# Handing the freed row buffer from the DVE carry save to the gpsimd gathers in the edge passes

A Trainium2 kernel in raw Bass, reviewed for correctness before it was run.

## The reference

~~~python
import numpy as np
import jax
import jax.numpy as jnp
def _softmax(x, axis=-1):
    return jax.nn.softmax(x, axis=axis)
def _gelu(x):
    return jax.nn.gelu(x, approximate=True)
def _silu(x):
    return jax.nn.silu(x)
def _sigmoid(x):
    return jax.nn.sigmoid(x)
def _layernorm(x, axis=-1, eps=1e-05):
    m = jnp.mean(x, axis=axis, keepdims=True)
    v = jnp.var(x, axis=axis, keepdims=True)
    return (x - m) / jnp.sqrt(v + eps)
def _scatter_add(tgt, idx, src, axis=0):
    return tgt.at[idx].add(src)
def _segment_sum(src, seg, n):
    return jax.ops.segment_sum(src, seg, n)
kernel_name = 'mk_gnn_resnorm_d4_gnn_r8_227f29'
def setup_inputs(seed: int=0):
    np.random.seed(seed)
    _w = jnp.asarray
    def _rec_inputs():
        import jax
        import jax.numpy as jnp
        _gk = jax.random.key(seed)
        x = -0.000202 + 1 * jax.random.normal(jax.random.fold_in(_gk, 1), (12500, 64), jnp.float32)
        src = jax.random.randint(jax.random.fold_in(_gk, 2), (400000,), 0, 12500, jnp.int32)
        dst = jax.random.randint(jax.random.fold_in(_gk, 3), (400000,), 0, 12500, jnp.int32)
        _o = jnp.argsort(dst, stable=True)
        src = src[_o]
        dst = dst[_o]
        edge_attr_32 = 0.000189758 + 1.00013 * jax.random.normal(jax.random.fold_in(_gk, 11), (400000, 32), jnp.float32)
        edge_attr_64 = -6.74381e-05 + 0.999835 * jax.random.normal(jax.random.fold_in(_gk, 12), (400000, 64), jnp.float32)
        return (x, src, dst, edge_attr_32, edge_attr_64)
    x, src, dst, edge_attr_32, edge_attr_64 = _rec_inputs()
    def _L0_gnn_setup():
        import jax, jax.numpy as jnp
        import numpy as np
        N_NODES = 12500
        N_EDGES = 200000
        D_FEAT = 64
        key = jax.random.key(seed)
        k1, k2, k3 = jax.random.split(key, 3)
        h = jax.random.normal(k1, (N_NODES, D_FEAT), dtype=jnp.float32)
        src = jax.random.randint(k2, (N_EDGES,), 0, N_NODES, dtype=jnp.int32)
        dst = jax.random.randint(k3, (N_EDGES,), 0, N_NODES, dtype=jnp.int32)
        edge_index = jnp.stack([src, dst], axis=0)
        return {'h': h, 'edge_index': edge_index}
    _L0_gnn_all = _L0_gnn_setup()
    _L0_gnn_in = {k: v for k, v in _L0_gnn_all.items() if k in ()}
    del _L0_gnn_all
    def _L1_gnn_setup():
        import jax, jax.numpy as jnp
        import numpy as np
        N_NODES = 6250
        N_EDGES = 156250
        D_FEAT = 64
        key = jax.random.key(seed)
        k1, k2, k3 = jax.random.split(key, 3)
        x = jax.random.normal(k1, (N_NODES, D_FEAT), dtype=jnp.float32)
        edge_attr = jax.random.normal(k2, (N_EDGES, D_FEAT), dtype=jnp.float32)
        edge_index = jax.random.randint(k3, (2, N_EDGES), 0, N_NODES, dtype=jnp.int64)
        return {'x': x, 'edge_attr': edge_attr, 'edge_index': edge_index}
    _L1_gnn_all = _L1_gnn_setup()
    _L1_gnn_in = {k: v for k, v in _L1_gnn_all.items() if k in ()}
    del _L1_gnn_all
    def _L2_gnn_setup():
        import jax, jax.numpy as jnp
        import numpy as np
        N = 12500
        E = 200000
        D_IN = 64
        D_HID = 64
        D_OUT = 64
        def _gcn_norm(edge_index, num_nodes):
            loops = jnp.arange(num_nodes, dtype=edge_index.dtype)
            row = jnp.concatenate([edge_index[0], loops])
            col = jnp.concatenate([edge_index[1], loops])
            ones = jnp.ones(row.shape[0], dtype=jnp.float32)
            deg = jax.ops.segment_sum(ones, col, num_segments=num_nodes)
            dis = jnp.where(deg > 0, jax.lax.rsqrt(deg), 0.0)
            norm = dis[row] * dis[col]
            return (row, col, norm)
        def _gcn_conv(h, W, b, row, col, norm, num_nodes):
            h = h @ W.T
            msg = h[row] * norm[:, None]
            out = jax.ops.segment_sum(msg, col, num_segments=num_nodes)
            return out + b
        key = jax.random.key(seed)
        k_x, k_src, k_dst, k_w1, k_b1, k_w2, k_b2 = jax.random.split(key, 7)
        x = jax.random.normal(k_x, (N, D_IN), dtype=jnp.float32)
        src = jax.random.randint(k_src, (E,), 0, N, dtype=jnp.int64)
        dst = jax.random.randint(k_dst, (E,), 0, N, dtype=jnp.int64)
        edge_index = jnp.stack([src, dst], axis=0)
        s1 = 1.0 / np.sqrt(D_IN)
        s2 = 1.0 / np.sqrt(D_HID)
        W1 = jax.random.uniform(k_w1, (D_HID, D_IN), jnp.float32, -s1, s1)
        b1 = jax.random.uniform(k_b1, (D_HID,), jnp.float32, -s1, s1)
        W2 = jax.random.uniform(k_w2, (D_OUT, D_HID), jnp.float32, -s2, s2)
        b2 = jax.random.uniform(k_b2, (D_OUT,), jnp.float32, -s2, s2)
        return {'x': x, 'edge_index': edge_index, 'W1': W1, 'b1': b1, 'W2': W2, 'b2': b2}
    _L2_gnn_all = _L2_gnn_setup()
    _L2_gnn_in = {k: v for k, v in _L2_gnn_all.items() if k in ('W1', 'b1', 'W2', 'b2')}
    del _L2_gnn_all
    def _L3_gnn_setup():
        import jax, jax.numpy as jnp
        import numpy as np
        import math
        N_NODES = 6250
        N_EDGES = 200000
        DIM = 64
        HEADS = 8
        EDGE_DIM = 32
        def graph_softmax(src, index, num_segments):
            smax = jax.ops.segment_max(src, index, num_segments=num_segments)
            smax = jnp.where(jnp.isfinite(smax), smax, 0.0)
            e = jnp.exp(src - smax[index])
            ssum = jax.ops.segment_sum(e, index, num_segments=num_segments) + 1e-12
            return e / ssum[index]
        key = jax.random.key(seed)
        ks = jax.random.split(key, 12)
        s = 1.0 / math.sqrt(DIM)
        se = 1.0 / math.sqrt(EDGE_DIM)
        return {'x': jax.random.normal(ks[0], (N_NODES, DIM), jnp.float32), 'edge_index': jax.random.randint(ks[1], (2, N_EDGES), 0, N_NODES), 'edge_attr': jax.random.normal(ks[2], (N_EDGES, EDGE_DIM), jnp.float32), 'WQ': jax.random.normal(ks[3], (DIM, DIM), jnp.float32) * s, 'bQ': jnp.zeros((DIM,), jnp.float32), 'WK': jax.random.normal(ks[4], (DIM, DIM), jnp.float32) * s, 'bK': jnp.zeros((DIM,), jnp.float32), 'WV': jax.random.normal(ks[5], (DIM, DIM), jnp.float32) * s, 'bV': jnp.zeros((DIM,), jnp.float32), 'WO': jax.random.normal(ks[6], (DIM, DIM), jnp.float32) * s, 'bO': jnp.zeros((DIM,), jnp.float32), 'We1': jax.random.normal(ks[7], (EDGE_DIM, EDGE_DIM), jnp.float32) * se, 'be1': jnp.zeros((EDGE_DIM,), jnp.float32), 'We2': jax.random.normal(ks[8], (EDGE_DIM, HEADS), jnp.float32) * se, 'be2': jnp.zeros((HEADS,), jnp.float32)}
    _L3_gnn_all = _L3_gnn_setup()
    _L3_gnn_in = {k: v for k, v in _L3_gnn_all.items() if k in ('WQ', 'bQ', 'WK', 'bK', 'WV', 'bV', 'WO', 'bO', 'We1', 'be1', 'We2', 'be2')}
    del _L3_gnn_all
    return {'x': x, 'src': src, 'dst': dst, 'edge_attr_32': edge_attr_32, 'edge_attr_64': edge_attr_64, 'L2_gnn_W1': _L2_gnn_in['W1'], 'L2_gnn_b1': _L2_gnn_in['b1'], 'L2_gnn_W2': _L2_gnn_in['W2'], 'L2_gnn_b2': _L2_gnn_in['b2'], 'L3_gnn_WQ': _L3_gnn_in['WQ'], 'L3_gnn_bQ': _L3_gnn_in['bQ'], 'L3_gnn_WK': _L3_gnn_in['WK'], 'L3_gnn_bK': _L3_gnn_in['bK'], 'L3_gnn_WV': _L3_gnn_in['WV'], 'L3_gnn_bV': _L3_gnn_in['bV'], 'L3_gnn_WO': _L3_gnn_in['WO'], 'L3_gnn_bO': _L3_gnn_in['bO'], 'L3_gnn_We1': _L3_gnn_in['We1'], 'L3_gnn_be1': _L3_gnn_in['be1'], 'L3_gnn_We2': _L3_gnn_in['We2'], 'L3_gnn_be2': _L3_gnn_in['be2']}
def reference(x, src, dst, edge_attr_32, edge_attr_64, L2_gnn_W1, L2_gnn_b1, L2_gnn_W2, L2_gnn_b2, L3_gnn_WQ, L3_gnn_bQ, L3_gnn_WK, L3_gnn_bK, L3_gnn_WV, L3_gnn_bV, L3_gnn_WO, L3_gnn_bO, L3_gnn_We1, L3_gnn_be1, L3_gnn_We2, L3_gnn_be2):
    import jax
    import jax.numpy as jnp
    def _L0_gnn_ref(h, edge_index):
        import jax, jax.numpy as jnp
        import numpy as np
        N_NODES = 12500
        N_EDGES = 200000
        D_FEAT = 64
        src, dst = (edge_index[0], edge_index[1])
        msgs = h[src]
        agg = jax.ops.segment_max(msgs, dst, num_segments=N_NODES)
        return jnp.where(jnp.isneginf(agg), jnp.zeros_like(agg), agg)
    def _L1_gnn_ref(x, edge_attr, edge_index):
        import jax, jax.numpy as jnp
        import numpy as np
        N_NODES = 6250
        N_EDGES = 156250
        D_FEAT = 64
        src = edge_index[0]
        dst = edge_index[1]
        messages = x[src] + x[dst] + edge_attr
        out = jax.ops.segment_sum(messages, dst, num_segments=x.shape[0])
        return out
    def _L2_gnn_ref(x, edge_index, W1, b1, W2, b2):
        import jax, jax.numpy as jnp
        import numpy as np
        N = 12500
        E = 200000
        D_IN = 64
        D_HID = 64
        D_OUT = 64
        def _gcn_norm(edge_index, num_nodes):
            loops = jnp.arange(num_nodes, dtype=edge_index.dtype)
            row = jnp.concatenate([edge_index[0], loops])
            col = jnp.concatenate([edge_index[1], loops])
            ones = jnp.ones(row.shape[0], dtype=jnp.float32)
            deg = jax.ops.segment_sum(ones, col, num_segments=num_nodes)
            dis = jnp.where(deg > 0, jax.lax.rsqrt(deg), 0.0)
            norm = dis[row] * dis[col]
            return (row, col, norm)
        def _gcn_conv(h, W, b, row, col, norm, num_nodes):
            h = h @ W.T
            msg = h[row] * norm[:, None]
            out = jax.ops.segment_sum(msg, col, num_segments=num_nodes)
            return out + b
        num_nodes = x.shape[0]
        row, col, norm = _gcn_norm(edge_index, num_nodes)
        h = _gcn_conv(x, W1, b1, row, col, norm, num_nodes)
        h = jax.nn.relu(h)
        out = _gcn_conv(h, W2, b2, row, col, norm, num_nodes)
        return out
    def _L3_gnn_ref(x, edge_index, edge_attr, WQ, bQ, WK, bK, WV, bV, WO, bO, We1, be1, We2, be2):
        import jax, jax.numpy as jnp
        import numpy as np
        import math
        N_NODES = 6250
        N_EDGES = 200000
        DIM = 64
        HEADS = 8
        EDGE_DIM = 32
        def graph_softmax(src, index, num_segments):
            smax = jax.ops.segment_max(src, index, num_segments=num_segments)
            smax = jnp.where(jnp.isfinite(smax), smax, 0.0)
            e = jnp.exp(src - smax[index])
            ssum = jax.ops.segment_sum(e, index, num_segments=num_segments) + 1e-12
            return e / ssum[index]
        num_nodes = x.shape[0]
        d_k = DIM // HEADS
        i, j = (edge_index[0], edge_index[1])
        Q = (x @ WQ + bQ).reshape(num_nodes, HEADS, d_k)
        K = (x @ WK + bK).reshape(num_nodes, HEADS, d_k)
        V = (x @ WV + bV).reshape(num_nodes, HEADS, d_k)
        query = Q[j]
        key = K[i]
        value = V[i]
        h = jax.nn.silu(edge_attr @ We1 + be1)
        bias = h @ We2 + be2
        scores = jnp.sum(query * key, axis=-1) / math.sqrt(d_k) + bias
        alpha = graph_softmax(scores, j, num_nodes)
        weighted = (alpha[..., None] * value).reshape(-1, DIM)
        attn_out = jax.ops.segment_sum(weighted, j, num_segments=num_nodes)
        return attn_out @ WO + bO
    edge_index = jnp.stack([src, dst])
    x = _layernorm(x + _L0_gnn_ref(x, edge_index), axis=-1)
    x = _layernorm(x + _L1_gnn_ref(x, edge_attr_64, edge_index), axis=-1)
    x = _layernorm(x + _L2_gnn_ref(x, edge_index, L2_gnn_W1, L2_gnn_b1, L2_gnn_W2, L2_gnn_b2), axis=-1)
    x = _layernorm(x + _L3_gnn_ref(x, edge_index, edge_attr_32, L3_gnn_WQ, L3_gnn_bQ, L3_gnn_WK, L3_gnn_bK, L3_gnn_WV, L3_gnn_bV, L3_gnn_WO, L3_gnn_bO, L3_gnn_We1, L3_gnn_be1, L3_gnn_We2, L3_gnn_be2), axis=-1)
    return x
_drawn_inputs = setup_inputs
def setup_inputs(seed=0):
    import zlib
    import numpy as np
    out = dict(_drawn_inputs(seed))
    spreads = {'L3_gnn_bQ': (0.0, 0.287),
     'L3_gnn_bK': (0.0, 0.8),
     'L3_gnn_bV': (0.0, 0.1),
     'L3_gnn_bO': (0.0, 0.1),
     'L3_gnn_be1': (0.0, 0.8),
     'L3_gnn_be2': (0.0, 0.8)}
    factors = {'L2_gnn_W1': 3.29}
    for name, (base, spread) in spreads.items():
        noise = np.random.default_rng([zlib.crc32(name.encode()), seed]).standard_normal(out[name].shape)
        drawn = base * np.exp(spread * noise) if base else spread * noise
        out[name] = jnp.asarray(drawn.astype(out[name].dtype))
    for name, factor in factors.items():
        out[name] = (out[name] * factor).astype(out[name].dtype)
    return out
~~~

## The kernel before

This version passed the check below.

Parts that the change does not touch are left out, as marked.

~~~python
import concourse.bass as bass
from concourse import mybir
from contextlib import ExitStack
P = 128
def ring(eng, count, step):
    with eng.Fori(0, count // 2) as g:
        step(2 * g, 0, g)
        step(2 * g + 1, 1, g)
    if count % 2:
        step(count - 1, 0, count // 2)
def chunks(eng, count, step):
    with eng.Fori(0, count) as c:
        step(c)
class Chain:
    def __init__(self, eng, sem, base=0):
        self.eng, self.sem, self.base, self.n = eng, sem, base, 0
    def __call__(self, ins):
        self.n += 1
        ins.then_inc(self.sem, 1)
        self.eng.wait_ge(self.sem, self.base + self.n)
def build_gnn(nc, x, src, dst, ea32, ea64, W1, b1, W2, b2, WQ, bQ, WK, bK, WV, bV, WO, bO,
              We1, be1, We2, be2, out):
    F32, I32 = mybir.dt.float32, mybir.dt.int32
    ALU, ACT, AX = mybir.AluOpType, mybir.ActivationFunctionType, mybir.AxisListType
    N, F = x.shape
    E = src.shape[0]
    D32 = ea32.shape[1]
    H = be2.shape[0]
    DK = F // H
    EP = E // P
    T = 125
    NB = EP // T
    TS = 25
    NS = T // TS
    NT = -(-N // P)
    NPAD = NT * P
    LAST = N - (NT - 1) * P
    CT = 14
    NC = NT // CT
    DB = 625
    NR = E // DB
    G4 = P // D32
    MG = 16
    NG = -(-T // MG)
    JB = MG // G4
    HT = CT // 2
    W3 = F + 2 * H
    A3 = F + H
    BIG = 1.5e38
    LOW = 1.0e30
    EPS = 1e-5
    nc_ctx = ExitStack()
    with nc_ctx as ctx:
        def dram(name, shape, dt=F32):
            return nc.dram_tensor(name, shape, dt).ap()
        def sem(name):
            return ctx.enter_context(nc.semaphore(name))
# ... lines 58 to 71 left out
        def keep(name, shape, dt=F32):
            return ctx.enter_context(nc.sbuf_tensor(name, shape, dt))
# ... lines 74 to 90 left out
        carry = keep("carry", [P, F])
        carry_ea = keep("carry_ea", [P, F])
        carry_q = keep("carry_q", [P, F])
        blk_mask = keep("blk_mask", [P, 2, T])
# ... lines 95 to 117 left out
        AR = nc.sbuf_bytes_remaining // 4 // 16 * 16 - 64
# ... lines 119 to 176 left out
        bank = [ctx.enter_context(nc.psum_tensor(f"bank{i}", [P, 512], F32)) for i in range(8)]
# ... lines 178 to 185 left out
        s_ends = sem("s_ends")
        s_ends_bc = sem("s_ends_bc")
        s_samp_f = sem("s_samp_f")
        s_samp_bc = sem("s_samp_bc")
        s_chain = sem("s_chain")
        s_setup_done = sem("s_setup_done")
        s_level1 = sem("s_level1")
        s_found = [sem(f"s_found{i}") for i in range(2)]
        s_found_f = [sem(f"s_found_f{i}") for i in range(2)]
        s_found_used = [sem(f"s_found_used{i}") for i in range(2)]
        s_search = sem("s_search")
        s_first = sem("s_first")
        s_shift = sem("s_shift")
        s_shifted = sem("s_shifted")
        s_sqrt = sem("s_sqrt")
        s_nodes = sem("s_nodes")
        e_idx = [sem(f"edge_idx{i}") for i in range(2)]
        e_scanned = [sem(f"edge_scanned{i}") for i in range(2)]
        e_stored = [sem(f"edge_stored{i}") for i in range(2)]
        e_free = [sem(f"edge_free{i}") for i in range(2)]
        e_mask = sem("edge_mask")
        e_carry = sem("edge_carry_saved")
        e_all_stored = sem("edge_all_stored")
        e_table = sem("edge_table_stored")
        node_var = sem("node_var")
        node_std = sem("node_std")
        class Seam:
            def __init__(self, name):
                self.t = sem(f"{name}_seam_transposed")
                self.scan = sem(f"{name}_seam_scanned")
                self.back = sem(f"{name}_seam_back")
                self.row = sem(f"{name}_seam_row")
                self.sum = sem(f"{name}_seam_sum")
                self.put = sem(f"{name}_seam_put")
        edge_seam = Seam("edge")
        class EdgePass:
            def __init__(self, i, name, table, scan, maximum, rows):
                self.i, self.table, self.scan, self.maximum, self.rows = i, table, scan, maximum, rows
                self.v = [i * ((NB + 1) // 2), i * (NB // 2)]
                self.gathered = [sem(f"{name}_gathered{i}") for i in range(2)]
                self.mask0 = NB * (i + 1) if i else 0
                self.carry0 = i * (NB + 1)
        class NodeStage:
            def __init__(self, i, name, product=True):
                self.norm0 = NC * i
                self.got = [sem(f"{name}_got{i}") for i in range(2)]
                self.chain = sem(f"{name}_chain")
                self.rows = sem(f"{name}_rows")
                if product:
                    self.z = sem(f"{name}_z")
                    self.zt = sem(f"{name}_z_transposed")
                    self.ztc = sem(f"{name}_zt_copied")
                    self.mm = sem(f"{name}_product")
        p0 = EdgePass(0, "max", x, scan_max, True, rows0)
        p1 = EdgePass(1, "sum1", tab_x1, scan_x1, False, rows12)
        p2 = EdgePass(2, "sum2", tab_t2, scan_t2, False, rows12)
        p3 = EdgePass(3, "sum3", tab_t3, scan_t3, False, rows12)
        n0, n1 = NodeStage(0, "n0", False), NodeStage(1, "n1", False)
        n2, n3, n4 = NodeStage(2, "n2"), NodeStage(2, "n3"), NodeStage(3, "n4")
        ea_seam, a_seam = Seam("ea"), Seam("att")
        ea_loaded = [sem(f"ea_loaded{i}") for i in range(2)]
        ea_scanned = [sem(f"ea_scanned{i}") for i in range(2)]
        ea_stored = [sem(f"ea_stored{i}") for i in range(2)]
        ea_carry = sem("ea_carry")
        mlp_in = sem("mlp_in")
        mlp_stored = [sem(f"mlp_stored{i}") for i in range(2)]
        mlp_T = sem("mlp_T")
        mlp_Tc = sem("mlp_Tc")
        mlp_z = sem("mlp_z")
        mlp_a = sem("mlp_a")
        mlp_b = sem("mlp_b")
        mlp_bc = sem("mlp_bc")
        s_zero_edge = sem("s_zero_edge")
        s_zeros = sem("s_zeros")
        x_loaded = sem("x_loaded")
        x_pad = sem("x_pad")
        x3_loaded = sem("x3_loaded")
        x3_stored = sem("x3_stored")
        qkv_mm = sem("qkv_mm")
        qkv_copied = sem("qkv_copied")
        q_tab = sem("q_tab")
        q_scat = sem("q_scat")
        q_first = sem("q_first")
# ... lines 269 to 310 left out
        def _(sp):
# ... lines 312 to 319 left out
                    sp.dma_start(o[d, d], w).then_inc(s_wt, 16)
                for i, w in enumerate((WQ, WK, WV)):
                    a = h * 3 * F + i * F
                    sp.dma_start(wqkv_bd[d, a:a + F], w).then_inc(s_wt, 16)
                nw += 6
            for i in range(G4):
                d = slice(i * D32, (i + 1) * D32)
                sp.dma_start(we1_bd[d, d], We1).then_inc(s_wt, 16)
                sp.dma_start(we2_bd[d, i * H:(i + 1) * H], We2).then_inc(s_wt, 16)
                sp.dma_start(be1_col[d, :], be1.rearrange("(p o) -> p o", o=1)).then_inc(s_wt, 16)
                nw += 3
            for b, o, k in ((be2, be2_row, MG), (b1, b1_row, 8), (b2, b2_row, 8), (bO, bo_row, 8)):
                n = b.shape[0]
                sp.dma_start(o[:, :].rearrange("o (k n) -> o k n", k=k),
                             b.rearrange("(o k n) -> o k n", o=1, k=1).to_broadcast([1, k, n])).then_inc(s_wt, 16)
                nw += 1
            for i, b in enumerate((bQ, bK, bV)):
                o = bqkv_row[:, :].rearrange("o (k i n) -> o k i n", k=2, i=3)[:, :, i, :]
                sp.dma_start(o, b.rearrange("(o k n) -> o k n", o=1, k=1).to_broadcast([1, 2, F])).then_inc(s_wt, 16)
                nw += 1
            assert nw == n_weights
            def edge_pass(p, layer0=False, fill=False):
                for k in range(2):
                    sp.dma_start(idx_st[:, k, :], src_v[:, k * T:(k + 1) * T]).then_inc(e_idx[k], 16)
                    sp.sem_inc(e_free[k], 1)
                if layer0:
                    sp.wait_ge(s_setup_done, 1)
                    for k in range(2):
                        sp.dma_start(flat(eat[:, k]), ea64_v[:, k * T * F:(k + 1) * T * F]).then_inc(ea_loaded[k], 16)
                    sp.dma_start(ea_in, ea32_v[:, 0:T * D32]).then_inc(mlp_in, 16)
                if fill:
                    sp.wait_ge(s_zeros, 1)
                def step(k, b, n, more=2):
                    sp.wait_ge(p.gathered[b], (n + 1) * (16 * T))
                    if more > 1:
                        sp.dma_start(idx_st[:, b, :], src_v[:, bass.ds((k + 2) * T, T)]).then_inc(e_idx[b], 16)
                    if layer0:
                        sp.wait_ge(ea_scanned[b], n + 1)
                        sp.dma_start(scan_v(scan_ea)[:, bass.ds(k * (T * F), T * F)], flat(eat[:, b])).then_inc(ea_stored[b], 16)
                        sp.wait_ge(mlp_bc, (k + 1) * NG)
                        sp.dma_start(bias_v[:, bass.ds(k * (T * H), T * H)], bias_o[:, b]).then_inc(mlp_stored[b], 16)
                        if more > 0:
                            sp.dma_start(ea_in, ea32_v[:, bass.ds((k + 1) * (T * D32), T * D32)]).then_inc(mlp_in, 16)
                    sp.wait_ge(e_scanned[b], n + (p.v[b] + 1))
                    sp.dma_start(scan_v(p.scan)[:, bass.ds(k * (T * F), T * F)], flat(p.rows[:, b])).then_inc(e_stored[b], 16)
                    if fill:
                        sp.dma_start(q_edge_v[:, bass.ds(k * (T * F), T * F)], zeros_z).then_inc(s_zero_edge, 16)
                    if layer0:
                        sp.wait_ge(ea_stored[b], (n + 1) * 16)
                        sp.wait_ge(mlp_stored[b], (n + 1) * 16)
                        if more > 1:
                            sp.wait_ge(ea_carry, k + 2)
                            sp.dma_start(flat(eat[:, b]), ea64_v[:, bass.ds((k + 2) * (T * F), T * F)]).then_inc(ea_loaded[b], 16)
                    sp.wait_ge(e_stored[b], (n + (p.v[b] + 1)) * 16)
                    sp.wait_ge(e_carry, k + (p.carry0 + 2))
                    sp.sem_inc(e_free[b], 1)
                with sp.Fori(0, NB // 2 - 1) as g:
                    step(2 * g, 0, g)
                    step(2 * g + 1, 1, g)
                step(NB - 3, 0, NB // 2 - 1)
                step(NB - 2, 1, NB // 2 - 1, more=1)
                step(NB - 1, 0, NB // 2, more=0)
                if fill:
                    sp.wait_ge(s_zero_edge, 16 * NB)
                sp.sem_inc(e_all_stored, 1)
            def store_rows(s, done, table, rows):
                def step(c):
                    sp.wait_ge(s.rows, c + 1)
                    sp.dma_start(chunk(tiles(table), c), chunk(rows, c)).then_inc(done, 16)
                chunks(sp, NC, step)
            edge_pass(p0, layer0=True)
            sp.wait_ge(x_pad, 1)
            sp.dma_start(xcur[:, 0:NT - 1, :], x[0:(NT - 1) * P, :].rearrange("(t p) f -> p t f", p=P)).then_inc(x_loaded, 16)
            sp.dma_start(xcur[0:LAST, NT - 1, :], x[(NT - 1) * P:N, :]).then_inc(x_loaded, 16)
            store_rows(n0, e_table, tab_x1, xcur)
            edge_pass(p1, fill=True)
            store_rows(n1, e_table, tab_t2, tcur)
            edge_pass(p2)
            store_rows(n2, e_table, tab_t3, tcur)
            edge_pass(p3)
            def tables(c):
                sp.wait_ge(n3.rows, c + 1)
                sp.dma_start(chunk(tiles(tab_x3), c), chunk(xcur, c)).then_inc(x3_stored, 16)
                sp.wait_ge(qkv_copied, (c + 1) * HT)
                sp.dma_start(chunk(tiles(tab_kv), c), chunk(kv_o, c)).then_inc(q_tab, 16)
                sp.dma_start(chunk(tiles(tab_q), c), chunk(q_o, c)).then_inc(q_tab, 16)
            chunks(sp, NC, tables)
            sp.wait_ge(x3_stored, 16 * NC)
            sp.wait_ge(q_scat, 16 * NT)
            sp.wait_ge(q_first, 16)
            sp.dma_start(q_edge[0:E, :].rearrange("(p t) f -> p t f", p=P)[:, 0, :], seam_row[:, 0:F]).then_inc(q_first_put, 16)
            sp.wait_ge(q_first_put, 16)
            sp.wait_ge(q_tab, 2 * 16 * NC)
            sp.sem_inc(a_slot, 1)
            for k in range(2):
                sp.dma_start(idx_st[:, k, :], src_v[:, k * T:(k + 1) * T]).then_inc(a_idx[k], 16)
            sp.dma_start(flat(qf), q_edge_v[:, 0:T * F]).then_inc(a_q, 16)
            sp.dma_start(flat(bias_i), bias_v[:, 0:T * H]).then_inc(a_bias, 16)
            def att(k, b, n, more=2):
# ... lines 419 to 424 left out
                    sp.dma_start(flat(qf), q_edge_v[:, bass.ds((k + 1) * (T * F), T * F)]).then_inc(a_q, 16)
                    sp.dma_start(flat(bias_i), bias_v[:, bass.ds((k + 1) * (T * H), T * H)]).then_inc(a_bias, 16)
                sp.wait_ge(a_scan, k + 1)
                sp.dma_start(scan_v(scan_att)[:, bass.ds(k * (T * W3), T * W3)], flat(acc[:, 1:T + 1, :])).then_inc(a_stored, 16)
                sp.wait_ge(a_stored, (k + 1) * 16)
                sp.sem_inc(a_slot, 1)
            with sp.Fori(0, NB // 2 - 1) as g:
                att(2 * g, 0, g)
                att(2 * g + 1, 1, g)
            att(NB - 3, 0, NB // 2 - 1)
            att(NB - 2, 1, NB // 2 - 1, more=1)
            att(NB - 1, 0, NB // 2, more=0)
            sp.wait_ge(a_stored, 16 * NB)
            sp.sem_inc(a_all_stored, 1)
            sp.wait_ge(a_seam.put, 16)
            sp.dma_start(xcur, tiles(tab_x3)).then_inc(x3_loaded, 16)
            with sp.Fori(0, NC - 1) as c:
                sp.wait_ge(n4.rows, c + 1)
                sp.dma_start(out[bass.ds(c * (CT * P), CT * P), :].rearrange("(t p) f -> p t f", p=P), chunk(xcur, c)).then_inc(out_rows, 16)
            sp.wait_ge(n4.rows, NC)
            a = (NC - 1) * CT
            sp.dma_start(out[a * P:(NT - 1) * P, :].rearrange("(t p) f -> p t f", p=P), xcur[:, a:NT - 1, :]).then_inc(out_rows, 16)
            sp.dma_start(out[(NT - 1) * P:N, :], xcur[0:LAST, NT - 1, :]).then_inc(out_rows, 16)
            sp.wait_ge(out_rows, 16 * (NC + 1))
        @block.gpsimd
        def _(pool):
            def gather(dst_ap, table, idx):
                return pool.indirect_dma_start(dst_ap, None, table, bass.IndirectOffsetOnAxis(ap=idx, axis=0))
            def scatter(table, idx, src_ap):
                return pool.indirect_dma_start(table, bass.IndirectOffsetOnAxis(ap=idx, axis=0), src_ap, None)
            pool.memset(ident[:, :], 0.0).then_inc(s_ident, 1)
            pool.iota(node_id[:, :], [[P, NT]], base=0, channel_multiplier=1, allow_small_or_imprecise_dtypes=True).then_inc(s_iota, 1)
            pool.iota(small[:, 0:1], [[0, 1]], base=0, channel_multiplier=1, allow_small_or_imprecise_dtypes=True).then_inc(s_iota, 1)
            pool.wait_ge(s_ident, 1)
            pool.affine_select(out=ident[:, :], in_=ident[:, :], compare_op=ALU.not_equal, fill=1.0, base=0,
                               pattern=[[-1, P]], channel_multiplier=1).then_inc(s_ident, 1)
            pool.wait_ge(s_setup_done, 1)
            def edge_pass(p):
                def step(k, b, n):
                    pool.wait_ge(e_idx[b], (n + (p.v[b] + 1)) * 16)
                    pool.wait_ge(e_free[b], n + (p.v[b] + p.i + 1))
                    pool.sem_inc(pool_begun, 1)
                    for t in range(T):
                        gather(p.rows[:, b, t, :], p.table, idx_st[:, b, t:t + 1]).then_inc(p.gathered[b], 16)
                ring(pool, NB, step)
            def seam_fix(scan, sm, i=1, width=F):
                gather(seam_row[:, 0:W3 if width == A3 else F], scan, seam_idx[:, :]).then_inc(sm.row, 16)
                pool.wait_ge(sm.sum, i)
                scatter(scan, seam_idx[:, :], seam_row[:, 0:W3 if width == A3 else F]).then_inc(sm.put, 16)
                pool.wait_ge(sm.put, 16 * i)
            def node_rows(s, pieces):
                per = 16 * CT * len(pieces)
                for c in range(NC):
                    if c >= 2:
                        pool.wait_ge(s.got[c % 2], per * (c // 2))
                    for t in range(c * CT, (c + 1) * CT):
                        for rows, scan in pieces:
                            gather(rows[:, t, :], scan, end_idx[:, t:t + 1]).then_inc(s.got[c % 2], 16)
            edge_pass(p0)
            pool.wait_ge(e_all_stored, 1)
            pool.wait_ge(s_level1, 1)
            for c in range(NC):
                if c >= 2:
                    pool.wait_ge(s_found_f[c % 2], c // 2)
                for i in range(CT):
                    t = c * CT + i
                    gather(found[:, c % 2, i, :], dst_rows, blk_idx[:, t:t + 1]).then_inc(s_found[c % 2], 16)
            seam_fix(scan_max, edge_seam, 1)
            seam_fix(scan_ea, ea_seam)
            pool.wait_ge(s_nodes, 1)
            node_rows(n0, [(got64, scan_max)])
            pool.wait_ge(e_table, 1 * 16 * NC)
            edge_pass(p1)
            pool.wait_ge(e_all_stored, 2)
            seam_fix(scan_x1, edge_seam, 2)
            node_rows(n1, [(got64, scan_x1), (got_ea, scan_ea)])
            pool.wait_ge(e_table, 2 * 16 * NC)
            edge_pass(p2)
            pool.wait_ge(e_all_stored, 3)
            seam_fix(scan_t2, edge_seam, 3)
            node_rows(n2, [(got64, scan_t2)])
            pool.wait_ge(e_table, 3 * 16 * NC)
            edge_pass(p3)
            pool.wait_ge(e_all_stored, 4)
            seam_fix(scan_t3, edge_seam, 4)
            node_rows(n3, [(got64, scan_t3)])
            pool.wait_ge(s_zero_edge, 16 * NB)
            pool.wait_ge(qkv_copied, HT * NC)
            for t in range(NT):
# ... lines 514 to 518 left out
            def att(k, b, n):
                pool.wait_ge(a_idx[b], (n + 1) * 16)
                for u in range(NS):
                    pool.wait_ge(a_free[u], k + 1)
                    pool.sem_inc(pool_begun, 1)
                    for t in range(TS):
                        i = u * TS + t
                        gather(kv[:, u, t, :], tab_kv, idx_st[:, b, i:i + 1]).then_inc(a_kv[u], 16)
            ring(pool, NB, att)
            pool.wait_ge(a_all_stored, 1)
            seam_fix(scan_att, a_seam, 1, A3)
            node_rows(n4, [(got, scan_att)])
        @block.scalar
        def _(act):
# ... lines 533 to 540 left out
            def mlp(k, b, n):
                for q in range(NG):
# ... lines 543 to 550 left out
                    act.activation(bias_o[:, b, t0 * H:(t0 + MG) * H], bank[2][:, 0:MG * H], ACT.Copy).then_inc(mlp_bc, 1)
            ring(act, NB, mlp)
            def conv(c, b, n):
                act.wait_ge(s_found[b], (n + 1) * (16 * CT))
# ... lines 555 to 580 left out
            def att(k):
                for u in range(NS):
                    act.wait_ge(a_arg, k * NS + (u + 1))
                    act.activation(acc[:, 1 + u * TS:1 + (u + 1) * TS, F:A3], arg[:, 0], ACT.Exp)
                    act.activation(keepf[:, u * TS:(u + 1) * TS, :], arg[:, 1], ACT.Exp).then_inc(a_exp, 1)
            chunks(act, NB, att)
            act.wait_ge(a_dexp, 1)
            act.activation(seam_m[0:A3, 3:5, :], seam_m[0:A3, 3:5, :], ACT.Exp).then_inc(a_dexped, 1)
            act.wait_ge(a_dexp, 2)
            act.activation(seam_m[:, 6:8, 0:A3], seam_m[:, 6:8, 0:A3], ACT.Exp).then_inc(a_dexped, 1)
            def stage4(c):
                copies(n4, c + 1)
                std(n4, c)
            chunks(act, NC, stage4)
        @block.tensor
        def _(pe):
            pe.wait_ge(s_ident, 2)
            pe.wait_ge(s_wt, 16 * n_weights)
            for i, w in enumerate((w1_bd, w2_bd)):
                pe.transpose(bank[i][:, 0:P], w[:, :], ident[:, :]).then_inc(s_wt_T, 1)
            pe.wait_ge(s_samp_f, 1)
            pe.wait_ge(s_zeroed, 1)
            pe.matmul(bank[2][:, :], ones_row[:, :], samp_f[0:1, 0:512], start=True, stop=True)
            pe.matmul(bank[3][:, 0:NR - 512], ones_row[:, :], samp_f[0:1, 512:NR], start=True, stop=True).then_inc(s_samp_bc, 1)
            pe.wait_ge(s_ends, 1)
            for i in range(2):
                pe.matmul(bank[6 + i][:, 0:P], ends_bc[:, i, :], ident[:, :], start=True, stop=True).then_inc(s_ends_bc, 1)
            def mlp(k, b, n):
                for q in range(NG):
                    g = k * NG + q
                    t0 = min(q * MG, T - MG)
                    if q == 0:
                        pe.wait_ge(mlp_in, (k + 1) * 16)
                    for j in range(JB):
                        i = pe.transpose(bank[0][:, j * P:(j + 1) * P],
                                         ea_in[:, t0 * D32 + j * P:t0 * D32 + (j + 1) * P], ident[:, :])
                    i.then_inc(mlp_T, 1)
                    pe.wait_ge(mlp_Tc, g + 1)
                    pe.matmul(bank[1][:, :], we1_bd[:, :], ea_T, start=True, stop=True).then_inc(mlp_z, 1)
                    pe.wait_ge(mlp_a, g + 1)
                    pe.matmul(bank[2][:, 0:MG * H], ones_row[:, :], be2_row[:, :], start=True, stop=False)
                    for j in range(JB):
                        i = pe.matmul(bank[2][:, j * G4 * H:(j + 1) * G4 * H], mlp_h[:, j * P:(j + 1) * P], we2_bd[:, :],
                                      start=False, stop=j == JB - 1)
                    i.then_inc(mlp_b, 1)
                    pe.wait_ge(mlp_bc, g + 1)
            pe.wait_ge(s_wt_cp, 2)
            pe.wait_ge(s_samp_f, 3)
            ring(pe, NB, mlp)
            def seam_turn(sm, i, tails, ready, width=F):
                pe.wait_ge(ready, i * (NB + 1))
                pe.transpose(bank[6][0:width, 0:P], tails, ident[:, :]).then_inc(sm.t, 1)
                pe.wait_ge(sm.scan, i)
                pe.transpose(bank[7][:, 0:width], seam[0:width, 1, :], ident[0:width, 0:width]).then_inc(sm.back, 1)
            seam_turn(ea_seam, 1, carry_ea[:, :], ea_carry)
            pe.wait_ge(ea_back_read, 1)
            seam_turn(edge_seam, 1, carry[:, :], e_carry)
            pe.wait_ge(s_first, 1)
            pe.wait_ge(s_shift, 2)
            pe.matmul(bank[3][:, 0:NT], shift1, row_first[:, 0:NT], start=True, stop=False)
            pe.matmul(bank[3][:, 0:NT], shift2, row_first[:, 1:NT + 1], start=False, stop=True).then_inc(s_shifted, 1)
            def product(s, z, w, brow):
                pe.wait_ge(s.ztc, 2 * z)
                for h, (a, b) in enumerate(((0, 4), (4, HT))):
                    pe.matmul(bank[2 + h][:, 0:(b - a) * P], ones_row[:, :], brow[:, 0:(b - a) * P], start=True, stop=False)
                    for j in range(a, b):
                        i = pe.matmul(bank[2 + h][:, (j - a) * P:(j - a + 1) * P], zT[:, j * P:(j + 1) * P], w[:, :],
                                      start=False, stop=j == b - 1)
                i.then_inc(s.mm, 1)
            def turn(s, z, v):
                pe.wait_ge(s.z, z)
                for j in range(HT):
                    i = pe.transpose(bank[j // 4][:, (j % 4) * P:(j % 4 + 1) * P], v(j), ident[:, :])
                i.then_inc(s.zt, 1)
            def from_z(j):
                return flat(zc[:, 2 * j:2 * j + 2, :])
            def stage2(c):
                turn(n2, c + 1, from_z)
                product(n2, c + 1, w1_bd, b1_row)
            def stage3(c):
                turn(n3, 2 * c + 1, from_z)
                product(n3, 2 * c + 1, w2_bd, b2_row)
                turn(n3, 2 * c + 2, from_z)
                pe.wait_ge(n3.ztc, 4 * c + 4)
                for j in range(HT):
                    if j >= 4:
                        pe.wait_ge(qkv_copied, c * HT + (j - 3))
                    pe.matmul(bank[4 + j % 4][:, 0:6 * F], ones_row[:, :], bqkv_row[:, :], start=True, stop=False)
                    pe.matmul(bank[4 + j % 4][:, 0:6 * F], zT[:, j * P:(j + 1) * P], wqkv_bd[:, :], start=False, stop=True)\
                      .then_inc(qkv_mm, 1)
            def stage4(c):
                turn(n4, c + 1, from_z)
                product(n4, c + 1, wo_bd, bo_row)
            seam_turn(edge_seam, 2, carry[:, :], e_carry)
            seam_turn(edge_seam, 3, carry[:, :], e_carry)
            chunks(pe, NC, stage2)
            seam_turn(edge_seam, 4, carry[:, :], e_carry)
            chunks(pe, NC, stage3)
            pe.wait_ge(a_tail, 1)
# ... lines 680 to 686 left out
        def _(dve):
            ch = Chain(dve, s_chain)
            for w in (w1_bd, w2_bd, wo_bd, wqkv_bd, we1_bd, we2_bd, carry, carry_ea, carry_q):
                dve.memset(w[:, :], 0.0)
            dve.memset(blk_idx[:, :], 0)
# ... lines 692 to 697 left out
                ch(dve.tensor_copy(ends_bc[:, i, :], dst_f[:, c:c + 1].to_broadcast([P, P])))
            dve.sem_inc(s_ends, 1)
            dve.memset(inside[:, 0:1], 0.0)
            ch(dve.tensor_tensor(inside[:, 1:EP], dst_f[:, 1:EP], dst_f[:, 0:EP - 1], ALU.is_equal))
            ch(dve.tensor_scalar(junk, dst_f, dst_f[:, 0:1], 0.0, ALU.is_equal, ALU.add, accum_out=small[:, 1:2]))
            dve.wait_ge(s_iota, 2)
            ch(dve.tensor_scalar(small[:, 2:3], small[:, 0:1], float(EP), -1.0, ALU.mult, ALU.add))
            ch(dve.tensor_tensor(seam_idx[:, :], small[:, 2:3], small[:, 1:2], ALU.add))
            dve.wait_ge(s_ends_bc, 2)
            first, last = bank[6][:, 0:P], bank[7][:, 0:P]
            ch(dve.tensor_copy(ends_bc[:, 0, :], first))
            ch(dve.memset(same[:, 0:1], 0.0))
            ch(dve.tensor_tensor(same[:, 1:P], ends_bc[:, 0, 1:P], last[:, 0:P - 1], ALU.is_equal))
            ch(dve.memset(through[:, 0:1], 0.0))
            ch(dve.tensor_tensor(through[:, 1:P], ends_bc[:, 0, 0:P - 1], last[:, 0:P - 1], ALU.is_equal))
            ch(dve.tensor_tensor(through[:, :], through[:, :], same[:, :], ALU.mult))
            for a, b in ((same, same_neg), (through, through_neg)):
                ch(dve.tensor_scalar(b[:, :], a[:, :], 1.0, None, ALU.subtract))
            dve.wait_ge(s_samp_f, 3)
            with dve.Fori(0, NT) as t:
                dve.tensor_scalar(junk[:, 0:NR], samp_bc, node_id[:, bass.ds(t, 1)], 0.0, ALU.is_lt, ALU.add,
                                  accum_out=cnt[:, bass.ds(t, 1)]).then_inc(s_search, 1)
                dve.wait_ge(s_search, t + 1)
            ch(dve.tensor_scalar(blk_base[:, :], cnt[:, :], 1.0, 0.0, ALU.subtract, ALU.max))
            ch(dve.tensor_copy(blk_idx[:, :], blk_base[:, :]))
            ch(dve.tensor_scalar(blk_base[:, :], blk_base[:, :], float(DB), None, ALU.mult))
            dve.sem_inc(s_level1, 1)
            dve.sem_inc(s_setup_done, 1)
            def run_scan(p, buf, c, mask, chain, maximum):
                for f in range(F):
                    i = dve.tensor_tensor_scan(buf[:, :, f], mask, buf[:, :, f], c[:, f:f + 1],
                                               ALU.add if maximum else ALU.mult, ALU.max if maximum else ALU.add)
                return i
            def mask_of(k, out, low=None):
                m = inside[:, bass.ds(k * T, T)]
                if low is None:
                    return dve.tensor_scalar(out, m, 1.0, None, ALU.mult)
                return dve.tensor_scalar(out, m, 1.0, low, ALU.subtract, ALU.mult)
            def edge_pass(p, layer0=False):
                dve.sem_inc(e_carry, 1)
                if layer0:
                    dve.sem_inc(ea_carry, 1)
                def step(k, b, n):
                    if layer0:
                        mask_of(k, blk_mask[:, 1, :]).then_inc(e_mask, 1)
                        dve.wait_ge(e_mask, k * 2 + 1)
                        dve.wait_ge(ea_loaded[b], (n + 1) * 16)
                        dve.wait_ge(ea_carry, k + 1)
                        run_scan(p, eat[:, b], carry_ea, blk_mask[:, 1, :], None, False).then_inc(ea_scanned[b], 1)
                        dve.wait_ge(ea_scanned[b], n + 1)
                        dve.tensor_copy(carry_ea[:, :], eat[:, b, T - 1, :]).then_inc(ea_carry, 1)
                        mask_of(k, blk_mask[:, 0, :], BIG).then_inc(e_mask, 1)
                        dve.wait_ge(e_mask, k * 2 + 2)
                    else:
                        mask_of(k, blk_mask[:, 0, :]).then_inc(e_mask, 1)
                        dve.wait_ge(e_mask, k + (p.mask0 + 1))
                    dve.wait_ge(p.gathered[b], (n + 1) * (16 * T))
                    dve.wait_ge(e_carry, k + (p.carry0 + 1))
                    run_scan(p, p.rows[:, b], carry, blk_mask[:, 0, :], None, p.maximum).then_inc(e_scanned[b], 1)
                    dve.wait_ge(e_scanned[b], n + (p.v[b] + 1))
                    dve.tensor_copy(carry[:, :], p.rows[:, b, T - 1, :]).then_inc(e_carry, 1)
                ring(dve, NB, step)
            def seam_scan(sm, i, maximum):
                a, b = (same_neg, through_neg) if maximum else (same, through)
                ch(dve.memset(seam[:, 1, 0:1], -BIG if maximum else 0.0))
                dve.wait_ge(sm.t, i)
                if maximum:
                    ch(dve.tensor_scalar(seam[:, 0, :], a[:, :], BIG, None, ALU.mult))
                    ch(dve.tensor_scalar(seam[:, 2, :], b[:, :], BIG, None, ALU.mult))
                    ch(dve.tensor_tensor(seam[0:F, 0, 1:P], bank[6][0:F, 0:P - 1], seam[0:F, 0, 1:P], ALU.add))
                    ch(dve.tensor_tensor_scan(seam[0:F, 1, 1:P], seam[0:F, 2, 1:P], seam[0:F, 0, 1:P], -BIG, ALU.add, ALU.max))
                else:
                    ch(dve.tensor_tensor(seam[0:F, 0, 1:P], bank[6][0:F, 0:P - 1], a[0:F, 1:P], ALU.mult))
                    ch(dve.tensor_tensor_scan(seam[0:F, 1, 1:P], b[0:F, 1:P], seam[0:F, 0, 1:P], 0.0, ALU.mult, ALU.add))
                dve.sem_inc(sm.scan, 1)
            def seam_add(sm, i, maximum):
                dve.wait_ge(sm.back, i)
                dve.wait_ge(sm.row, 16 * i)
                dve.tensor_tensor(seam_row[:, 0:F], seam_row[:, 0:F], bank[7][:, 0:F],
                                  ALU.max if maximum else ALU.add).then_inc(sm.sum, 1)
            edge_pass(p0, layer0=True)
            for b in range(2):
                dve.sem_inc(s_found_used[b], 1)
# ... lines 781 to 796 left out
            dve.sem_inc(s_shift, 2)
            seam_scan(ea_seam, 1, False)
            dve.wait_ge(ea_seam.back, 1)
            ch(dve.tensor_copy(ln_a[:, 0, :], bank[7][:, 0:F]))
            dve.sem_inc(ea_back_read, 1)
            seam_scan(edge_seam, 1, True)
            seam_add(edge_seam, 1, True)
            dve.wait_ge(edge_seam.put, 16)
            dve.wait_ge(ea_seam.row, 16)
            dve.tensor_tensor(seam_row[:, 0:F], seam_row[:, 0:F], ln_a[:, 0, :], ALU.add).then_inc(ea_seam.sum, 1)
            dve.wait_ge(s_shifted, 1)
            ch(dve.tensor_tensor(deg[:, :], bank[3][:, 0:NT], row_first[:, 0:NT], ALU.subtract))
# ... lines 809 to 817 left out
            ch(dve.reciprocal(dis[:, :], dis[:, :]))
            dve.wait_ge(ea_seam.put, 16)
            ch(dve.memset(xcur[:, NT - 1, :], 0.0))
            dve.sem_inc(x_pad, 1)
# ... lines 822 to 906 left out
            KA = 1 + 1 + NS * 7 + 2
# ... lines 908 to 953 left out
            dve.wait_ge(a_init, 1)
            chunks(dve, NB, att)
            dve.wait_ge(a_all_stored, 1)
            def spread(out, m):
# ... lines 958 to 1011 left out
_INS = ['x', 'src', 'dst', 'edge_attr_32', 'edge_attr_64', 'L2_gnn_W1', 'L2_gnn_b1', 'L2_gnn_W2', 'L2_gnn_b2',
        'L3_gnn_WQ', 'L3_gnn_bQ', 'L3_gnn_WK', 'L3_gnn_bK', 'L3_gnn_WV', 'L3_gnn_bV', 'L3_gnn_WO', 'L3_gnn_bO',
        'L3_gnn_We1', 'L3_gnn_be1', 'L3_gnn_We2', 'L3_gnn_be2']
def kernel(**inputs):
# ... lines 1016 to 1021 left out
    for name in _INS:
        a = _np.ascontiguousarray(inputs[name])
        arrays[f"in_{name}_dram"] = a
        args.append(nc.dram_tensor(f"in_{name}_dram", a.shape, _mybir.dt.from_np(a.dtype), kind="ExternalInput").ap())
    out = nc.dram_tensor("out_0_dram", inputs["x"].shape, _mybir.dt.float32, kind="ExternalOutput").ap()
# ... lines 1027 to 1030 left out
~~~

## The change

The change takes the wait on the saved scan carry off the SP queue, so SP can release a row buffer once its store has landed. The gpsimd queue now waits on `e_carry` itself before it gathers into that buffer again. The `e_carry` count is shifted by one with an extra increment in the first pass, so the first gather waits for a value of at least one, and the DVE and PE waits follow the shift. The `ea_carry` wait moves earlier in the SP step and is taken on every trip.

~~~diff
--- before.py
+++ after.py
@@ -223,9 +223,9 @@
                 self.i, self.table, self.scan, self.maximum, self.rows = i, table, scan, maximum, rows
                 self.v = [i * ((NB + 1) // 2), i * (NB // 2)]
                 self.gathered = [sem(f"{name}_gathered{i}") for i in range(2)]
                 self.mask0 = NB * (i + 1) if i else 0
-                self.carry0 = i * (NB + 1)
+                self.carry0 = i * (NB + 1) + 1
         class NodeStage:
             def __init__(self, i, name, product=True):
                 self.norm0 = NC * i
                 self.got = [sem(f"{name}_got{i}") for i in range(2)]
@@ -357,8 +357,9 @@
                         sp.wait_ge(ea_scanned[b], n + 1)
                         sp.dma_start(scan_v(scan_ea)[:, bass.ds(k * (T * F), T * F)], flat(eat[:, b])).then_inc(ea_stored[b], 16)
                         sp.wait_ge(mlp_bc, (k + 1) * NG)
                         sp.dma_start(bias_v[:, bass.ds(k * (T * H), T * H)], bias_o[:, b]).then_inc(mlp_stored[b], 16)
+                        sp.wait_ge(ea_carry, k + 2)
                         if more > 0:
                             sp.dma_start(ea_in, ea32_v[:, bass.ds((k + 1) * (T * D32), T * D32)]).then_inc(mlp_in, 16)
                     sp.wait_ge(e_scanned[b], n + (p.v[b] + 1))
                     sp.dma_start(scan_v(p.scan)[:, bass.ds(k * (T * F), T * F)], flat(p.rows[:, b])).then_inc(e_stored[b], 16)
@@ -367,12 +368,10 @@
                     if layer0:
                         sp.wait_ge(ea_stored[b], (n + 1) * 16)
                         sp.wait_ge(mlp_stored[b], (n + 1) * 16)
                         if more > 1:
-                            sp.wait_ge(ea_carry, k + 2)
                             sp.dma_start(flat(eat[:, b]), ea64_v[:, bass.ds((k + 2) * (T * F), T * F)]).then_inc(ea_loaded[b], 16)
                     sp.wait_ge(e_stored[b], (n + (p.v[b] + 1)) * 16)
-                    sp.wait_ge(e_carry, k + (p.carry0 + 2))
                     sp.sem_inc(e_free[b], 1)
                 with sp.Fori(0, NB // 2 - 1) as g:
                     step(2 * g, 0, g)
                     step(2 * g + 1, 1, g)
@@ -462,8 +461,9 @@
             def edge_pass(p):
                 def step(k, b, n):
                     pool.wait_ge(e_idx[b], (n + (p.v[b] + 1)) * 16)
                     pool.wait_ge(e_free[b], n + (p.v[b] + p.i + 1))
+                    pool.wait_ge(e_carry, k + p.carry0)
                     pool.sem_inc(pool_begun, 1)
                     for t in range(T):
                         gather(p.rows[:, b, t, :], p.table, idx_st[:, b, t:t + 1]).then_inc(p.gathered[b], 16)
                 ring(pool, NB, step)
@@ -626,14 +626,14 @@
                     pe.wait_ge(mlp_bc, g + 1)
             pe.wait_ge(s_wt_cp, 2)
             pe.wait_ge(s_samp_f, 3)
             ring(pe, NB, mlp)
-            def seam_turn(sm, i, tails, ready, width=F):
-                pe.wait_ge(ready, i * (NB + 1))
+            def seam_turn(sm, i, tails, ready, extra=1, width=F):
+                pe.wait_ge(ready, i * (NB + 1) + extra)
                 pe.transpose(bank[6][0:width, 0:P], tails, ident[:, :]).then_inc(sm.t, 1)
                 pe.wait_ge(sm.scan, i)
                 pe.transpose(bank[7][:, 0:width], seam[0:width, 1, :], ident[0:width, 0:width]).then_inc(sm.back, 1)
-            seam_turn(ea_seam, 1, carry_ea[:, :], ea_carry)
+            seam_turn(ea_seam, 1, carry_ea[:, :], ea_carry, 0)
             pe.wait_ge(ea_back_read, 1)
             seam_turn(edge_seam, 1, carry[:, :], e_carry)
             pe.wait_ge(s_first, 1)
             pe.wait_ge(s_shift, 2)
@@ -735,8 +735,9 @@
                 return dve.tensor_scalar(out, m, 1.0, low, ALU.subtract, ALU.mult)
             def edge_pass(p, layer0=False):
                 dve.sem_inc(e_carry, 1)
                 if layer0:
+                    dve.sem_inc(e_carry, 1)
                     dve.sem_inc(ea_carry, 1)
                 def step(k, b, n):
                     if layer0:
                         mask_of(k, blk_mask[:, 1, :]).then_inc(e_mask, 1)
~~~

## The check

The check is the build for the chip, then a run in the instruction-level simulator with its race detector on. The run must end, and the outputs must be finite and agree with the reference within bounds. The ways it can end:

A. it passes
B. a data race: two accesses to the same memory (SBUF, PSUM or DRAM) that nothing orders, a PSUM bank conflict among them
C. a semaphore race: a wait that different increments can meet, or an increment or clear that is not ordered with a wait and can change what the wait sees
D. deadlock or hang: instructions wait on each other for ever, whether the build finds the cycle, the simulator stops, or the run times out
E. NaN or inf turns up in an output or on the way
F. wrong values: finite, but they differ from the reference by more than the check allows
G. a read of memory that was never written or still holds another tile's data, or an access out of bounds
H. the build refuses the kernel: no space, an operand or instruction that the hardware rules do not allow, or a check of the builder such as low-precision accumulation
I. the chip stops the program with an error

## The review, before the run

Sizes: EP = 3125, T = 125, NB = 25, NC = 7. The ring alternates buffers 0 and 1, and trip 24 uses buffer 0.

**`e_carry` counts.** Pass 0 adds 2 at its start and every later pass adds 1. Each pass then adds 25 from the carry copies, so the total after pass i is 26(i+1)+1. DVE waits for `k + carry0 + 1` = 26i+k+2, which is the opening value at k = 0 and includes the copy of trip k-1 afterwards. PE waits for `i * (NB + 1) + extra`: 27, 53, 79 and 105 for the edge seams, which are the totals. With `extra` 0 the `ea_carry` seam waits for 26 = 1+25. These are safe.

**Row buffers inside a pass.** Pool writes `p.rows[:, b]`, DVE scans it and copies its last row into `carry`, and SP stores it. Pool waits for `e_carry` ≥ 26i+k+1, exactly the value after the copy of trip k-2. `e_free` still follows SP's wait on `e_stored`. Both readers are therefore done before the next gather. The same waits show that both waiters on `gathered[b]` have passed before it rises again.

**Deadlock.** Trip 0 of pass i > 0 needs 26i+1, already present. Trip 1 needs the opening increment, which DVE makes without waiting for a gather. In pass 0 these are 1 and 2, both from `sem_inc`. `sp.wait_ge(ea_carry, k + 2)` follows SP's wait on `ea_scanned[b]`, and the copy comes next on DVE, so no cycle appears. The maximum, 26, is reached.

**`eat`, `ea_in`, `bias_o`.** The `eat` refill still comes after the `ea_carry` wait in SP program order. The wait is now unconditional, so the last `carry_ea` copy is also ordered before the pass ends. `ea_in` and `bias_o` keep `mlp_bc` and `mlp_stored`.

**End of a pass.** The removed line, `sp.wait_ge(e_carry, k + (p.carry0 + 2))`, also ran on trip 24. It put the last carry copy before `sp.sem_inc(e_all_stored, 1)`. SP now knows only `e_scanned[0]`, which the scan raises before `dve.tensor_copy(carry[:, :], p.rows[:, b, T - 1, :])` is issued. Trip 23's copy is still covered, because trip 24's scan waits for it. Trip 24's copy is not: Pool's last `e_carry` wait is 25, and that copy raises it to 27.

In passes 1 to 3 the next user of the arena comes after `seam_fix`. That waits on `sm.sum`, which follows DVE, PE's seam transpose and the full `e_carry`. These are ordered.

Pass 0 differs. After `pool.wait_ge(e_all_stored, 1)` and the old `s_level1`, Pool gathers straight into `found[:, c % 2, i, :]`, before any `seam_fix`. The first two chunks carry no further wait.

**Does `found` share bytes with `rows0`?** The allocation lines are not shown, so this must be estimated. `found` needs 2·14·625 = 17500 words per partition. `found_f` appears to be a separate buffer of the same size, 35000 words together. `rows0` and `eat` take 16000 each, `ea_in` 4000 and `bias_o` 2000. The Trainium skill's SBUF page gives about 208 KiB usable, or 53248 words, less the kept tensors. All of this cannot be live side by side, so `found` and `found_f` almost certainly reuse the first pass's arena.

The copy reads words 7936 to 8000 of `rows0`. If both tensors start at word 0, gather 12 of the first chunk writes words 7500 to 8125, on top of them. If `found_f` covers them instead, ACT's write follows `s_found`, which inherits the same missing edge. The DVE `sem_inc(s_found_used[b], 1)` does not wait for that copy either.

In time the copy should finish during SP's 4 MB store, so values would survive. A detector that works from ordering would still report the gather's write against the DVE read.

**Other checks.** Shapes, dtypes, PSUM banks and arithmetic are unchanged. The increments of `e_carry` all come from DVE, and the seam handshake separates passes.

The place deserving least trust is the end of pass 0, between the last carry copy and the `found` gathers. The main doubt is the unseen arena layout.

A 21%, B 69%, C 3%, D 3%, E 1%, F 1%, G 1%, H 1%, I 0%
Forecast: B

## The result

The version failed with a data race.

~~~text
RaceCondition: Single-core race (core 0)
WRITE(arena) without proper synchronization with prior op READ(arena) which is DVE instruction #3429, but this WRITE is only synchronized with DVE instructions through #3428. The current op is SDMA packets on SWDGE queue 0 (qPoolDynamic) engines 0,1,2,3,4,5,6,7,8,9,10,11,12,13,14,15 (#3137 on engine 0).
Prior Instruction I-10595 : DVE TensorCopy wait:S[edge_scanned0]>=13 out=[dt.float32@carry_set:[[64, 128], [1, 64]]] in=[dt.float32@arena_set+7936:[[41968, 128], [1, 64]]]  update:S[edge_carry_saved]++1
Current Instruction I-1941 :  PL DMACopy out=[dt.int32@arena_set+7500:[[41968, 128], [1, 625]]] in=[dt.int32@in_dst_dram_set:[[625, 640], [1, 625]], dt.int32@blk_idx_set+12:[[98, 128], [1, 1]], R[Pool_last_index_1939]] queue=qPoolDynamic mode=Copy oob_is_err=True cce_op=AluOpType.bypass single_packet=False ant_dge_precooked=False  update:S[s_found0]+=16
~~~

## The repair

A later version passed the same check. Against the failing version:

~~~diff
--- before.py
+++ after.py
@@ -374,18 +374,19 @@
                     sp.sem_inc(e_free[b], 1)
                 with sp.Fori(0, NB // 2 - 1) as g:
                     step(2 * g, 0, g)
                     step(2 * g + 1, 1, g)
                 step(NB - 3, 0, NB // 2 - 1)
                 step(NB - 2, 1, NB // 2 - 1, more=1)
                 step(NB - 1, 0, NB // 2, more=0)
                 if fill:
                     sp.wait_ge(s_zero_edge, 16 * NB)
+                sp.wait_ge(e_carry, p.carry0 + 1 + NB)
                 sp.sem_inc(e_all_stored, 1)
             def store_rows(s, done, table, rows):
                 def step(c):
                     sp.wait_ge(s.rows, c + 1)
                     sp.dma_start(chunk(tiles(table), c), chunk(rows, c)).then_inc(done, 16)
                 chunks(sp, NC, step)
             edge_pass(p0, layer0=True)
             sp.wait_ge(x_pad, 1)
             sp.dma_start(xcur[:, 0:NT - 1, :], x[0:(NT - 1) * P, :].rearrange("(t p) f -> p t f", p=P)).then_inc(x_loaded, 16)
~~~

## Why

**The fault.** The change deletes `sp.wait_ge(e_carry, k + (p.carry0 + 2))` from SP's step. On the last trip that line had a second job: it held back `sp.sem_inc(e_all_stored, 1)` until DVE had finished the last carry copy. The replacement, `pool.wait_ge(e_carry, k + p.carry0)`, guards only the reuse of a row buffer two trips later. No later trip of the pass guards the last copy, and trip 0 of pass 1, where Pool's wait is for 27, comes after the `found` gathers.

**Counts.** NB is 25 and pass 0 has `carry0` = 1. In trip 24, Pool waits for `e_carry` ≥ 25, which is the copy of trip 22. Trip 24's scan waits for ≥ 26, which covers the copy of trip 23. Trip 24's own copy raises the count to 27. In the failing version neither SP nor Pool waits for 27 before the `found` gathers.

**The first access.** The message names a DVE TensorCopy with `wait:S[edge_scanned0]>=13`. Buffer 0 takes the even trips, so trip 24 has n = 12 and waits for n + 1 = 13 in pass 0. This is `dve.tensor_copy(carry[:, :], p.rows[:, b, T - 1, :])`. It reads `arena_set+7936`, which is 124 · 64, so buffer 0 of `rows0` starts at word 0 of the arena.

**The second access.** Pool's DMACopy writes `arena_set+7500` for 625 words, indexed by `blk_idx_set+12`, and updates `s_found0`. In `gather(found[:, c % 2, i, :], dst_rows, blk_idx[:, t:t + 1])` that is c = 0, i = 12, since 12 · 625 = 7500. `found` therefore also starts at word 0. Gathers 0 to 11 end at word 7499. Gather 12 covers words 7500 to 8124 and is the first to overlap the words 7936 to 7999 that the copy reads.

**The order that exists.** SP waits for `e_scanned[0]`, stores the rows, waits for the store and raises `e_all_stored`. Pool passes `pool.wait_ge(e_all_stored, 1)` and gathers. The chain starts at the scan's increment, and the copy is the next DVE operation. This matches the message: synchronised through DVE instruction #3428, while the read is #3429. `s_level1` adds nothing, because DVE raises it before any edge pass.

**The repair.** One line does it: `sp.wait_ge(e_carry, p.carry0 + 1 + NB)`, placed before `sp.sem_inc(e_all_stored, 1)`. In pass 0 it waits for 1 + 1 + 25 = 27, the count that only trip 24's copy can bring. In pass i it waits for 26i + 27, again that pass's total. Pool's gathers then follow the copy's completion through `e_all_stored`. This is a real ordering edge, so it cures the race rather than hiding it. The wait is paid once per pass, where the deleted line was paid on every trip.

In passes 1 to 3 the line appears to be redundant. There `seam_fix` waits on `sm.sum`, which comes after PE's seam transpose, and that transpose already waits for the full `e_carry`. The repair diff holds nothing else, so the rest of the change stands: the shift of `carry0`, the extra increment, the `extra` argument, the moved `ea_carry` wait and Pool's new wait.

**Not settled.** The tool stopped at the first conflict, so the failing run does not show whether later `found` writes would have been reported too. The passing run shows that the check reports nothing more once this edge is in place.

## On a chip

Nothing in the failing code orders the two accesses, so on a chip the gather could overwrite the row while DVE still reads it, and wrong bits would reach `carry` and the seam transpose. Timing makes that unlikely: the same scan increment releases both the small copy and SP's store of about 4 MB, which takes roughly eleven microseconds by the fit, made on SWDGE transfers, on the Trainium skill's DMA page (DMA: Bandwidth & Descriptors). No chip run is shown, so this rests on the code and that page.

## The review in hindsight

The review forecast B and named the exact pair. The deciding step was to ask what else the deleted wait protected on its last trip: "It put the last carry copy before `sp.sem_inc(e_all_stored, 1)`." It then compared Pool's last wait, 25, with the final count, 27.

The second step was to look for the first user of the arena after pass 0, and to see that the `found` gathers start before any `seam_fix`. Passes 1 to 3 were cleared by the seam handshake, which the printed code supports; no run tests it, since the failing run stopped in pass 0 and the repair adds the wait to every pass.

The shared storage was inferred from a size budget and marked as the main doubt. The tool confirmed it, down to gather 12 and words 7500 and 7936. There is no real flaw to name.

## What to carry to other kernels

When a wait inside a loop is moved to another engine, list everything it ordered, including what follows the loop. A wait for the reuse of a buffer two trips later leaves the last trips uncovered, so compare the final count of the semaphore with the largest value waited for on a path that the next owner's first access follows. A wait on an engine that the next owner does not follow does not count. Where a "stage done" signal alone hands the memory on, it must cover every reader of the buffers, small side copies included, and not only the store.
